# A change to a kernel

A Trainium2 kernel in raw Bass. Each change is traced through the code before it is run; then its result is given, and at the end why.

## The inputs

The reference program's inputs, by name, type and shape:

~~~text
x: float32 [4, 256, 128]
ctx_512: float32 [4, 1601, 64]
L0_xattn_Wk: float32 [128, 128]
L0_xattn_bk: float32 [128]
L0_xattn_Wq: float32 [128, 128]
L0_xattn_bq: float32 [128]
L0_xattn_Wv: float32 [128, 128]
L0_xattn_bv: float32 [128]
L0_xattn_Wck: float32 [64, 128]
L0_xattn_bck: float32 [128]
L0_xattn_Wcq: float32 [128, 128]
L0_xattn_bcq: float32 [128]
L0_xattn_Wcv: float32 [64, 128]
L0_xattn_bcv: float32 [128]
L0_xattn_Wp: float32 [128, 128]
L0_xattn_bp: float32 [128]
L0_ffn_router_w: float32 [8, 128]
L0_ffn_w_gate: float32 [8, 256, 128]
L0_ffn_w_up: float32 [8, 256, 128]
L0_ffn_w_down: float32 [8, 128, 256]
L1_xattn_Wq: float32 [128, 128]
L1_xattn_bq: float32 [128]
L1_xattn_Wk: float32 [64, 128]
L1_xattn_bk: float32 [128]
L1_xattn_Wv: float32 [64, 128]
L1_xattn_bv: float32 [128]
L1_ffn_w_gate: float32 [128, 8]
L1_ffn_w_noise: float32 [128, 8]
L1_ffn_Wd: float32 [8, 128, 64]
L1_ffn_bd: float32 [8, 64]
L1_ffn_Wu: float32 [8, 64, 128]
L1_ffn_bu: float32 [8, 128]
L2_xattn_ln1_g: float32 [128]
L2_xattn_ln1_b: float32 [128]
L2_xattn_ln2_g: float32 [128]
L2_xattn_ln2_b: float32 [128]
L2_xattn_a1_wq: float32 [16, 128, 32]
L2_xattn_a1_wk: float32 [16, 128, 32]
L2_xattn_a1_wv: float32 [16, 128, 32]
L2_xattn_a1_li1_w: float32 [512, 128]
L2_xattn_a1_li1_b: float32 [128]
L2_xattn_a1_lnx_g: float32 [128]
L2_xattn_a1_lnx_b: float32 [128]
L2_xattn_a1_lny_g: float32 [128]
L2_xattn_a1_lny_b: float32 [128]
L2_xattn_a1_ln3_g: float32 [128]
L2_xattn_a1_ln3_b: float32 [128]
L2_xattn_a1_li2_w: float32 [128, 512]
L2_xattn_a1_li2_b: float32 [512]
L2_xattn_a1_li3_w: float32 [512, 128]
L2_xattn_a1_li3_b: float32 [128]
L2_xattn_a2_wq: float32 [16, 128, 32]
L2_xattn_a2_wk: float32 [16, 64, 32]
L2_xattn_a2_wv: float32 [16, 64, 32]
L2_xattn_a2_li1_w: float32 [512, 128]
L2_xattn_a2_li1_b: float32 [128]
L2_xattn_a2_lnx_g: float32 [128]
L2_xattn_a2_lnx_b: float32 [128]
L2_xattn_a2_lny_g: float32 [64]
L2_xattn_a2_lny_b: float32 [64]
L2_xattn_a2_ln3_g: float32 [128]
L2_xattn_a2_ln3_b: float32 [128]
L2_xattn_a2_li2_w: float32 [128, 512]
L2_xattn_a2_li2_b: float32 [512]
L2_xattn_a2_li3_w: float32 [512, 128]
L2_xattn_a2_li3_b: float32 [128]
L2_ffn_W1: float32 [8, 128, 512]
L2_ffn_b1: float32 [8, 512]
L2_ffn_W2: float32 [8, 512, 128]
L2_ffn_b2: float32 [8, 128]
L2_ffn_Wr: float32 [128, 8]
L2_ffn_br: float32 [8]
L2_ffn_gamma: float32 [128]
L2_ffn_beta: float32 [128]
L3_xattn_Wq: float32 [128, 1024]
L3_xattn_Wk: float32 [64, 1024]
L3_xattn_Wv: float32 [64, 1024]
L3_xattn_Wo: float32 [1024, 128]
L3_xattn_bo: float32 [128]
L3_ffn_gate_w: float32 [8, 128]
L3_ffn_w1: float32 [8, 128, 512]
L3_ffn_w2: float32 [8, 512, 128]
~~~

## The kernel

This version passes the check below. Parts that the changes do not touch are left out, as marked.

~~~python
from contextlib import ExitStack, contextmanager
import concourse.bass as bass
from concourse import mybir
F32 = mybir.dt.float32
F32R = mybir.dt.float32r
ALU = mybir.AluOpType
ACT = mybir.ActivationFunctionType
AX = mybir.AxisListType
P = 128
B, T, C = 4, 256, 128
TC, CC = 1601, 64
KA = CC + 1
TCE = TC + 1
NT = B * T // P
QT = T // P
H = 16
E = 8
CT = -(-TC // P)
LAST = TC - (CT - 1) * P
EPS = 1e-5
LOWEST = -3.0e38
# ... lines 22 to 31 left out
    def __init__(self, eng, sem, base=0):
        self.eng, self.sem, self.base, self.n = eng, sem, base, 0
# ... lines 34 to 37 left out
class Space:
# ... lines 39 to 44 left out
    def __call__(self, name, shape, dt=F32):
        return self.es.enter_context(self.nc.sbuf_tensor(f"{self.name}_{name}", shape, dt))
def bcast(ap, shape):
    return ap.to_broadcast(shape)
def rows(dram, n=P):
    return dram.rearrange("(a n) -> a n", a=1).to_broadcast([n, dram.shape[0]])
def layernorm(nc, name, src, dst, gain=None, shift=None, width=C, groups=1, last=P):
# ... lines 52 to 104 left out
def transpose_tokens(nc, name, g, src, outs, width=C):
# ... lines 106 to 151 left out
def split_context(nc, name, g, ctx, src=None):
# ... lines 153 to 199 left out
def run_heads(eng, heads, step):
    def fixed(b, c):
        def at(d):
            i = b * heads + c + d
            return Head(i // heads, i % heads, i, i // 2, i % 2) if 0 <= i < B * heads else None
        return at
    def looped(b, k, c):
        def at(d):
            return Head(b, k * 2 + c + d, k * 2 + b * heads + c + d, k + (b * heads + c + d) // 2, (c + d) % 2)
        return at
    for c in (-2, -1):
        step(fixed(0, c))
    for b in range(B):
        for c in range(min(heads, 2)):
            step(fixed(b, c))
        if heads > 2:
            with eng.Fori(0, (heads - 4) // 2) as k:
                step(looped(b, k, 2))
                step(looped(b, k, 3))
            step(fixed(b, heads - 2))
            step(fixed(b, heads - 1))
    for c in range(2):
        step(fixed(B, c))
def after(eng, sem, n):
    if not isinstance(n, int) or n > 0:
        eng.wait_ge(sem, n)
def cross_attention(nc, name, g, ctx, w, normT, y, heads, D, scale, add, key_bias, query_bias):
    D1 = D + 1
    WD = w.shape[2]
# ... lines 229 to 233 left out
    with Space(nc, name) as sb:
        ws = sb("w", [P, heads, WD])
        WQ = D + KA + 1
        wqs = [sb(f"wq{s}", [P, WQ]) for s in range(2)]
        qT = [sb(f"qT{s}", [D, T]) for s in range(2)]
# ... lines 239 to 243 left out
        negm = [sb(f"negm{s}", [P, QT]) for s in range(2)]
        PT = [sb(f"PT{s}", [P, CT, T]) for s in range(2)]
        zT = [sb(f"zT{s}", [KA, T]) for s in range(2)]
        rl = [sb(f"rl{s}", [P, QT]) for s in range(2)]
        p_q, p_qk = g.bank[0][:, 0:T], g.bank[0][:, T:2 * T]
        p_m = g.bank[0][CC:KA, 0:T]
        p_s, p_st = [g.bank[2], g.bank[3]], [g.bank[4], g.bank[5]]
        p_z = [g.bank[6 + s][0:KA, 0:T] for s in range(2)]
        p_o = g.bank[1][:, 0:QT * D1].rearrange("p (a d) -> p a d", d=D1)
# ... lines 253 to 255 left out
        with stage(nc, name, *names) as (
# ... lines 257 to 264 left out
                def step(at):
                    q = at(2)
                    if q:
                        after(pool, qk_mm, q.i - 1)
                        nc.gpsimd.tensor_copy(wqs[q.u][:], ws[:, bass.ds(q.h, 1), 0:WQ].rearrange("p a d -> p (a d)")).then_inc(w_set, 1)
                run_heads(pool, heads, step)
            @block.tensor
            def _(pe):
                pe.wait_ge(w_in, 16)
                def step(at):
# ... lines 275 to 302 left out
                    for j in range(NJ):
# ... lines 304 to 316 left out
                        if o and j == 2:
# ... lines 318 to 320 left out
                            for a in range(QT):
                                mm = nc.tensor.matmul(p_o[:, a, :], zT[o.u][:, a * P:(a + 1) * P],
# ... lines 323 to 331 left out
                    if f:
# ... lines 333 to 335 left out
                        for a in range(QT):
                            mm = nc.tensor.matmul(p_m[:, a * P:(a + 1) * P], negm[f.u][:, a:a + 1], g.ident[:], start=True, stop=True)
# ... lines 338 to 343 left out
            def _(act):
                def step(at):
                    q, m = at(2), at(0)
                    if m:
                        after(act, z_mm, m.i - 1)
                        for n in range(NG):
                            act.wait_ge(st_mm, m.i * NG + n + 1)
                            k = min(2, CT - 2 * n)
                            r = P if k == 2 else LAST
                            nc.scalar.activation(PT[m.u][0:r, 2 * n:2 * n + k, :].rearrange("p t q -> p (t q)"),
                                                 p_st[n % 2][0:r, 0:k * T], ACT.Exp, scale=scale).then_inc(exp_done, 1)
                    if q:
                        act.wait_ge(qk_mm, q.i + 1)
                        after(act, st_mm, (q.i - 1) * NG)
                        for s in range(2):
                            nc.scalar.copy(q_hi[q.u][s * CC:(s + 1) * CC, :], p_qk[0:CC, :]).then_inc(q_hi_done, 1)
                run_heads(act, heads, step)
            @block.vector
            def _(dve):
                def step(at):
                    q, f, o = at(2), at(1), at(-2)
                    if o:
                        dve.wait_ge(z_mm, o.i + 1)
                        nc.vector.tensor_copy(zT[o.u][:], p_z[o.u]).then_inc(z_sb, 1)
                    for j in range(NJ):
                        if f:
                            dve.wait_ge(s_mm, f.i * NJ + j + 1)
                            nc.vector.tensor_reduce(mx[f.u][:, j:j + 1], p_s[j % 2][:, 0:CW[j % len(CW)]], AX.X,
                                                    ALU.max).then_inc(max_done, 1)
                        if q and j == 2:
                            dve.wait_ge(q_mm, q.i + 1)
                            if query_bias:
                                nc.vector.tensor_scalar(qT[q.u][:], p_q[0:D, :], wqs[q.u][0:D, D + KA:WQ], None, ALU.add).then_inc(q_sb, 1)
                            else:
                                nc.vector.tensor_copy(qT[q.u][:], p_q[0:D, :]).then_inc(q_sb, 1)
                        if o and j == 4:
                            dve.wait_ge(o_mm, o.i + 1)
                            nc.vector.reciprocal(rl[o.u][:], p_o[:, :, D]).then_inc(recip_done, 1)
                            dve.wait_ge(recip_done, o.i + 1)
                            for a in range(QT):
                                dst = y[:, o.b * QT + a, bass.ds(o.h * D, D)]
                                if add:
                                    ins = nc.vector.scalar_tensor_tensor(out=dst, in0=p_o[:, a, 0:D], scalar=rl[o.u][:, a:a + 1],
                                                                         in1=dst, op0=ALU.mult, op1=ALU.add)
                                else:
                                    ins = nc.vector.tensor_scalar(dst, p_o[:, a, 0:D], rl[o.u][:, a:a + 1], None, ALU.mult)
                            ins.then_inc(y_done, 1)
                        if q and key_bias and j == 5:
                            dve.wait_ge(qk_mm, q.i + 1)
                            nc.vector.tensor_copy(kb[q.u][CC:KA, :], p_qk[CC:KA, :]).then_inc(kb_done, 1)
                    if f:
                        dve.wait_ge(max_done, f.i * NJ + NJ)
                        nc.vector.tensor_reduce(negm[f.u][:], mx[f.u][:].rearrange("p (a c) -> p a c", a=QT), AX.X,
                                                ALU.max, negate=True).then_inc(negm_done, 1)
                        dve.wait_ge(m_mm, f.i + 1)
                        row = q_lo[f.u][CC:KA, :]
                        if key_bias:
                            dve.wait_ge(kb_done, f.i + 1)
                            nc.vector.tensor_tensor(top[CC:KA, :], p_m, kb[f.u][CC:KA, :], ALU.subtract).then_inc(top_done, 1)
                            dve.wait_ge(top_done, f.i + 1)
                            nc.vector.tensor_tensor(row, top[CC:KA, :], kb[f.u][CC:KA, :], ALU.add).then_inc(m_done, 1)
                        else:
                            nc.vector.tensor_copy(row, p_m).then_inc(m_done, 1)
                    if q:
                        dve.wait_ge(q_hi_done, 2 * q.i + 2)
                        nc.vector.tensor_tensor(q_lo[q.u][0:CC, :], p_qk[0:CC, :], q_hi[q.u][0:CC, :].bitcast(F32),
# ... lines 410 to 598 stand in the diff
                    i_ = p_s[n % 2][:, 0:H * D].rearrange("p (h d) -> p h d", d=D)
                    if bv is None:
# ... lines 601 to 645 stand in the diff
        def _(dve):
            nc.vector.tensor_tensor(dst[:], dst[:], src[:], ALU.add).then_inc(added, 1)
            dve.wait_ge(added, 1)
def linear(nc, name, g, srcT, kc, w, bias, dst):
    with Space(nc, name) as sb:
        ws = sb("w", [P, kc, C])
        bs = sb("b", [P, C])
        with stage(nc, name, "in_", "product", "used", "step") as (block, in_, product, used, step):
            @block.sync
            def _(sp):
                sp.dma_start(ws[:], w.rearrange("(k p) c -> p k c", p=P)).then_inc(in_, 16)
                sp.dma_start(bs[:], rows(bias)).then_inc(in_, 16)
            @block.tensor
            def _(pe):
                pe.wait_ge(in_, 32)
                for n in range(NT):
                    for k in range(kc):
                        mm = nc.tensor.matmul(g.bank[n // 4][:, n % 4 * P:(n % 4 + 1) * P], srcT[:, k, n * P:(n + 1) * P],
                                              ws[:, k, :], start=(k == 0), stop=(k == kc - 1))
                    if n % 4 == 3:
                        mm.then_inc(product, 1)
# ... lines 667 to 675 left out
def hidden(nc, name, g, srcT, w, bias, dstT, fc):
    with Space(nc, name) as sb:
        ws = sb("w", [P, fc * P])
        bs = sb("b", [P, fc])
        with stage(nc, name, "in_", "product", "done") as (block, in_, product, done):
            @block.sync
            def _(sp):
                sp.dma_start(ws[:], w).then_inc(in_, 16)
                sp.dma_start(bs[:], bias).then_inc(in_, 16)
# ... lines 685 to 694 left out
            def _(act):
                for n in range(2 * fc):
                    f, half = n // 2, n % 2
                    act.wait_ge(product, n + 1)
                    nc.scalar.activation(dstT[:, f, half * 512:half * 512 + 512], g.bank[n % 4][:], ACT.Gelu,
                                         bias=bs[:, f:f + 1]).then_inc(done, 1)
def experts(nc, name, g, srcT, w1, b1, w2, wts, dst, kind, FC, FP=P):
# ... lines 702 to 706 left out
    with Space(nc, name) as sb:
# ... lines 708 to 714 left out
        with stage(nc, name, "w_in0", "w_in1", "up_mm", "up_free", "gate_done", "h_done", "down_mm", "down_free") as (
                block, w_in0, w_in1, up_mm, up_free, gate_done, h_done, down_mm, down_free):
            w_in = [w_in0, w_in1]
# ... lines 718 to 729 left out
            def _(pe):
                pe.sem_inc(down_mm, 2)
                with pe.Fori(0, E // 2) as k:
                    for u in range(2):
                        e = k * 2 + u
                        pe.wait_ge(w_in[u], (k + 1) * NW)
                        for n in range(NH):
# ... lines 737 to 740 left out
                            mm = nc.tensor.matmul(p_up[s][0:FP, :], w1s[u][:, f * FP:(f + 1) * FP], x, start=True, stop=True)
# ... lines 742 to 959 left out
def expert_choice(nc, name, g, srcT, wr, wts, keep):
    with Space(nc, name) as sb:
# ... lines 962 to 967 left out
        before = sb("before", [P, QT, T])
# ... lines 969 to 971 left out
        with stage(nc, name, "in_", "logits", "exp_in", "exp_out", "made", "wide", "spread", "compared", "step") as (
# ... lines 973 to 983 left out
            def _(pe):
# ... lines 985 to 988 left out
                for b in range(B):
                    pe.wait_ge(wide_done, b + 1)
                    for e in range(E):
# ... lines 992 to 994 left out
                        for a in range(QT):
                            mm = nc.tensor.matmul(g.bank[1 + i % 4][:, a * P:(a + 1) * P], prw[:, b % 2, e, a, :], g.ident[:],
# ... lines 997 to 1009 left out
            def _(dve):
# ... lines 1011 to 1028 left out
                for b in range(B):
# ... lines 1030 to 1040 left out
                    dve.sem_inc(made, 1)
# ... lines 1042 to 1055 left out
def build(nc, a, out, sublayers=8):
    with ExitStack() as es:
        def sb(name, shape):
            return es.enter_context(nc.sbuf_tensor(name, shape, F32))
        g = Global()
        g.bank = [es.enter_context(nc.psum_tensor(f"bank{i}", [P, 512], F32)) for i in range(8)]
        g.ident = sb("ident", [P, P])
# ... lines 1063 to 1067 left out
        with stage(nc, "start", "in_", "made") as (block, in_, made):
# ... lines 1069 to 1073 left out
            def _(pool):
                nc.gpsimd.memset(g.ident[:], 0.0).then_inc(made, 1)
                pool.wait_ge(made, 1)
                nc.gpsimd.affine_select(out=g.ident[:], in_=g.ident[:], compare_op=ALU.not_equal, fill=1.0, base=0,
                                        pattern=[[-1, P]], channel_multiplier=1).then_inc(made, 1)
                pool.wait_ge(made, 2)
        g.ctx = Context(lambda n, shape, dt: es.enter_context(nc.sbuf_tensor(n, shape, dt)))
# ... lines 1081 to 1083 left out
            transpose_tokens(nc, name + "_xnT", g, xn, [(xnT, None, None)])
        def cross(name, w, y, heads, D, scale, add, key_bias, bq=True):
            cross_attention(nc, name + "cross", g, g.ctx, w, xnT, y, heads, D, scale, add, key_bias, bq)
        def l0_attention():
            normed("l0a")
# ... lines 1089 to 1095 stand in the diff
                linear(nc, "l0out", g, yT, 1, a["L0_xattn_Wp"], a["L0_xattn_bp"], x)
        def l0_ffn():
            normed("l0f")
            router(nc, "l0router", g, "mixer", xnT, a["l0_wr"], wts)
            experts(nc, "l0experts", g, xnT, a["l0_w1"], None, a["l0_w2"], wts, x, "silu", 2)
        def l1_attention():
            normed("l1a")
            cross("l1", a["l1_wc"], x, 1, C, 1.0, True, True)
# ... lines 1104 to 1114 left out
        def l2_attention():
            W = H * 32
            with Space(nc, "l2a") as s:
                x1 = s("x1", [P, NT, C])
                r = s("r", [P, NT, C])
                layernorm(nc, "l2_ln0", x[:], xn[:])
                layernorm(nc, "l2_ln1", xn[:], x1[:], a["L2_xattn_ln1_g"], a["L2_xattn_ln1_b"])
                layernorm(nc, "l2_a1ln", x1[:], xn[:])
                with Space(nc, "l2a1") as s1:
                    kvn = s1("kvn", [P, 1, B * T])
# ... lines 1125 to 1131 stand in the diff
                layernorm(nc, "l2_ln2", r[:], x1[:], a["L2_xattn_ln2_g"], a["L2_xattn_ln2_b"])
                layernorm(nc, "l2_a2ln", x1[:], xn[:])
                transpose_tokens(nc, "l2_a2T", g, xn, [(xnT, a["L2_xattn_a2_lnx_g"], a["L2_xattn_a2_lnx_b"])])
                context_norm(nc, "l2ctx", g.ctx, a["ctx_512"], a["L2_xattn_a2_lny_g"], a["L2_xattn_a2_lny_b"])
                split_context(nc, "l2split", g, g.ctx)
                with Space(nc, "l2a2") as s1:
                    y = s1("y", [P, NT, W])
                    cross("l2", a["l2_wc"], y, H, 32, 32 ** -0.5, False, False, bq=False)
# ... lines 1140 to 1163 left out
        def l3_attention():
            normed("l3a")
            with Space(nc, "l3a") as s:
                y = s("y", [P, NT, H * 64])
                split_context(nc, "l3split", g, g.ctx, a["ctx_512"])
                cross("l3", a["l3_wc"], y, H, 64, 64 ** -0.5, False, False, bq=False)
                yT = s("yT", [P, 8, B * T])
                transpose_tokens(nc, "l3yT", g, y, [(yT, None, None)], width=H * 64)
# ... lines 1172 to 1179 left out
            @block.sync
            def _(sp):
                sp.dma_start(xv(out), x[:]).then_inc(stored, 16)
                sp.wait_ge(stored, 16)
# ... lines 1184 to 1195 stand in the diff
        w[:, :, 0:D] = wq.reshape(C, n, D)
        w[0:D, :, D:D + CC] = wk.reshape(CC, n, D).transpose(2, 1, 0)
        w[0:D, :, D + CC] = bk.reshape(n, D).T
        w[0:D, :, D + KA] = bq.reshape(n, D).T
        w[0:CC, :, D + KA + 1:-1] = wv.reshape(CC, n, D)
        w[CC, :, D + KA + 1:-1] = bv.reshape(n, D)
        w[CC, :, -1] = 1.0
        return w
    def down(w, FP):
        return w.reshape(E, -1, FP, C).transpose(0, 2, 1, 3).reshape(E, FP, -1)
# ... lines 1206 to 1213 stand in the diff
    a["l0_w1"] = np.concatenate([f("L0_ffn_w_gate").transpose(0, 2, 1), f("L0_ffn_w_up").transpose(0, 2, 1)], 2)
    a["l0_w2"] = down(f("L0_ffn_w_down").transpose(0, 2, 1), P)
    a["l1_wc"] = cross(f("L1_xattn_Wq"), f("L1_xattn_bq"), f("L1_xattn_Wk"), f("L1_xattn_bk"),
                       f("L1_xattn_Wv"), f("L1_xattn_bv"), C)
# ... lines 1218 to 1223 stand in the diff
        a[p + "li2_bT"] = f(p + "li2_b").reshape(4, P).T
    a["l2_b1"] = f("L2_ffn_b1").reshape(E, 4, P).transpose(0, 2, 1)
    a["l2_w2"] = down(f("L2_ffn_W2"), P)
    a["l3_wc"] = cross(f("L3_xattn_Wq"), zero(H * 64), f("L3_xattn_Wk"), zero(H * 64),
                       f("L3_xattn_Wv"), zero(H * 64), 64)
    a["l3_wr"] = f("L3_ffn_gate_w").T
    a["l3_w2"] = down(f("L3_ffn_w2"), P)
    return {n: np.ascontiguousarray(w) for n, w in a.items()}
SUBLAYERS = 8
def kernel(**inputs):
    import numpy as np
# ... lines 1235 to 1243 left out
~~~

## The check

Each version is built for the chip and then run in the instruction-level simulator with its race detector on. The run must end, and the outputs must be finite and agree with the reference within bounds. A version can fail by a data race, a semaphore race, a deadlock, NaN or inf, wrong values, a read of memory that it has not written, or a refusal by the build. The simulator fills memory that was never written with NaN and refuses most reads of bytes that still belong to an earlier tile.

## Change 1, to the kernel above

~~~diff
--- before.py
+++ after.py
@@ -410,189 +410,198 @@
                                                 ALU.subtract).then_inc(q_lo_done, 1)
                 run_heads(dve, heads, step)
                 dve.wait_ge(y_done, B * heads)
-def self_attention(nc, name, g, wq, wk, bq, bk, wv, bv, qsrcT, kvsrcT, y, D, scale, causal):
+def self_attention(nc, name, g, wqk, bqk, wv, bv, qsrcT, kvsrcT, y, D, scale, causal):
     D1 = D + 1
     DP = 32
-    KM = DP + 1
-    NHEAD = 64 if bq is not None else 32
+    R = 3 * DP
     with Space(nc, name) as sb:
         wvs = sb("wv", [C, H * D])
         bvs = sb("bv", [P, H * D]) if bv is not None else None
+        bs = sb("b", [R, H, 2]) if bqk is not None else None
+        ws = sb("w", [C, H, 2, DP])
         V = sb("V", [P, NT, H, D1])
-        ones = sb("ones", [P, 1])
-        mask = sb("mask", [P, QT, T]) if causal else None
-        sm = sb("masked", [P, QT, T]) if causal else None
-        wqs = [sb(f"wq{s}", [C, DP]) for s in range(2)]
-        wks = [sb(f"wk{s}", [C, DP]) for s in range(2)]
-        bs = [sb(f"b{s}", [DP, 2]) for s in range(2)] if bq is not None else None
-        qT = [sb(f"qT{s}", [KM, T]) for s in range(2)]
-        kT = [sb(f"kT{s}", [KM, T]) for s in range(2)]
+        sums = sb("sums", [P, D1])
+        mask = sb("mask", [P, 2, P]) if causal else None
+        mask_r = sb("mask_r", [P, 2, P], F32R) if causal else None
+        ident_r = sb("ident_r", [P, P], F32R) if causal else None
+        wst = [sb(f"wst{s}", [C, 2, 3, DP]) for s in range(2)]
+        vst = [sb(f"vst{s}", [P, QT, D1]) for s in range(2)]
+        qst = [sb(f"qst{s}", [R + 1, T], F32R) for s in range(2)]
+        kst = [sb(f"kst{s}", [R + 1, T], F32R) for s in range(2)]
         negm = [sb(f"negm{s}", [P, QT]) for s in range(2)]
         PT = [sb(f"PT{s}", [P, QT, T]) for s in range(2)]
-        PD = [sb(f"PD{s}", [P, QT, P]) for s in range(2)]
+        PM = [sb(f"PM{s}", [P, T + P]) for s in range(2)] if not causal else None
+        PS = [sb(f"PS{s}", [P, T]) for s in range(2)] if not causal else None
+        zT = [sb(f"zT{s}", [D1, T]) for s in range(2)]
         rl = [sb(f"rl{s}", [P, QT]) for s in range(2)]
-        p_qk, p_m = g.bank[0], g.bank[1]
-        p_s, p_st, p_o = [g.bank[2], g.bank[3]], [g.bank[4], g.bank[5]], [g.bank[6], g.bank[7]]
-        names = ["wv_in", "head_in0", "head_in1", "consts", "select_begun", "v_mm", "v_sb", "qk_mm", "qk_sb", "s_mm", "masked", "s_read",
-                 "negm_done", "m_mm", "q_final", "st_mm", "exp_done", "diag_done", "pv_mm", "recip_done", "out_free", "head_begun"]
+        p_qk = [g.bank[0][0:R, 0:T], g.bank[0][0:R, T:2 * T]]
+        p_m = g.bank[1][64:65, 0:T]
+        p_o = g.bank[1][:, T:T + QT * D1].rearrange("p (a d) -> p a d", d=D1)
+        p_s, p_st = [g.bank[2], g.bank[3]], [g.bank[4], g.bank[5]]
+        p_z = [g.bank[6 + s][0:D1, 0:T] for s in range(2)]
+        names = ["w_in", "consts", "v_mm", "v_sb", "w_set", "v_set", "waits_taken", "qk_mm", "hi_done", "lo_done", "s_mm",
+                 "negm_done", "m_mm", "m_done", "st_mm", "exp_done", "select_done", "z_mm", "z_sb", "o_mm", "recip_done", "y_done"]
         with stage(nc, name, *names) as (
-                block, wv_in, head_in0, head_in1, consts, select_begun, v_mm, v_sb, qk_mm, qk_sb, s_mm, masked, s_read, negm_done,
-                m_mm, q_final, st_mm, exp_done, diag_done, pv_mm, recip_done, out_free, head_begun):
-            head_in = [head_in0, head_in1]
-            def pipeline(eng, step):
-                step(-1, 1, 0)
-                step(0, 0, 0)
-                with eng.Fori(0, (H - 2) // 2) as k:
-                    step(k * 2 + 1, 1, k + 1, True)
-                    step(k * 2 + 2, 0, k + 1, True)
-                step(H - 1, 1, H // 2)
-                step(H, 0, (H + 1) // 2)
-            def fronts(h, inner):
-                return inner or h + 1 < H
-            def mids(h, inner):
-                return inner or 0 <= h < H
-            def backs(h, inner):
-                return inner or 1 <= h
+                block, w_in, consts, v_mm, v_sb, w_set, v_set, waits_taken, qk_mm, hi_done, lo_done, s_mm,
+                negm_done, m_mm, m_done, st_mm, exp_done, select_done, z_mm, z_sb, o_mm, recip_done, y_done):
+            W_IN = 32 + 16 * (bv is not None) + 16 * (bqk is not None)
             @block.sync
             def _(sp):
-                sp.dma_start(wvs[:], wv).then_inc(wv_in, 16)
+                sp.dma_start(wvs[:], wv).then_inc(w_in, 16)
+                sp.dma_start(ws[:], wqk).then_inc(w_in, 16)
                 if bv is not None:
-                    sp.dma_start(bvs[:], rows(bv)).then_inc(wv_in, 16)
-                with sp.Fori(0, B) as b:
-                    def load(h, u):
-                        i = b * H + h
-                        if isinstance(h, int) and h < 2:
-                            sp.wait_ge(qk_sb, b * H)
-                        else:
-                            sp.wait_ge(qk_sb, i - 1)
-                        sp.dma_start(wqs[u][:], wq[bass.ds(h, 1), :, :].rearrange("a k t -> (a k) t")).then_inc(head_in[u], 16)
-                        sp.dma_start(wks[u][:], wk[bass.ds(h, 1), :, :].rearrange("a k t -> (a k) t")).then_inc(head_in[u], 16)
-                        if bq is not None:
-                            sp.dma_start(bs[u][:, 0:1], bq[bass.ds(h, 1), :, :].rearrange("a k t -> (a k) t")).then_inc(head_in[u], 16)
-                            sp.dma_start(bs[u][:, 1:2], bk[bass.ds(h, 1), :, :].rearrange("a k t -> (a k) t")).then_inc(head_in[u], 16)
-                    load(0, 0)
-                    load(1, 1)
-                    with sp.Fori(0, (H - 2) // 2) as k:
-                        load(k * 2 + 2, 0)
-                        load(k * 2 + 3, 1)
+                    sp.dma_start(bvs[:], rows(bv)).then_inc(w_in, 16)
+                if bqk is not None:
+                    sp.dma_start(bs[:], bqk).then_inc(w_in, 16)
             @block.gpsimd
             def _(pool):
+                nc.gpsimd.memset(sums[:, 0:D], 0.0).then_inc(consts, 1)
+                pool.wait_ge(consts, 1)
+                nc.gpsimd.memset(sums[:, D:D1], 1.0).then_inc(consts, 1)
+                pool.wait_ge(consts, 2)
                 if causal:
-                    nc.gpsimd.memset(mask[:], 0.0).then_inc(masked, 1)
-                    pool.wait_ge(masked, 1)
-                    nc.gpsimd.affine_select(out=mask[:], in_=mask[:], compare_op=ALU.is_ge, fill=LOWEST, base=0,
-                                            pattern=[[P, QT], [-1, T]], channel_multiplier=1).then_inc(consts, 1)
-                with pool.Fori(0, B) as b:
-                    def step(h, u, pair, inner=False):
-                        if not mids(h, inner):
-                            return
-                        i = b * H + h
-                        pool.wait_ge(exp_done, i + 1)
-                        if inner or h >= 2:
-                            pool.wait_ge(pv_mm, i - 1)
-                        pool.sem_inc(select_begun, 1)
-                        for a in range(QT):
-                            ins = nc.gpsimd.affine_select(out=PD[u][:, a, :], in_=PT[u][:, a, a * P:(a + 1) * P],
-                                                          compare_op=ALU.is_ge if causal else ALU.is_gt, fill=0.0, base=0,
-                                                          pattern=[[1 if causal else -1, P]],
-                                                          channel_multiplier=-1 if causal else 1)
-                        ins.then_inc(diag_done, 1)
-                    pipeline(pool, step)
+                    nc.gpsimd.memset(mask[:], 0.0).then_inc(consts, 1)
+                    pool.wait_ge(consts, 3)
+                    for k, sign in ((0, 1), (1, -1)):
+                        nc.gpsimd.affine_select(out=mask[:, k, :], in_=mask[:, k, :], compare_op=ALU.is_ge, fill=-1e30, base=0,
+                                                pattern=[[-sign, P]], channel_multiplier=sign).then_inc(consts, 1)
+                        pool.wait_ge(consts, 4 + k)
+                    nc.gpsimd.tensor_copy(mask_r[:], mask[:]).then_inc(consts, 1)
+                    pool.wait_ge(consts, 6)
+                    nc.gpsimd.tensor_copy(ident_r[:], g.ident[:]).then_inc(consts, 1)
+                    pool.wait_ge(consts, 7)
+                pool.wait_ge(w_in, W_IN)
+                pool.wait_ge(v_sb, NT)
+                def step(at):
+                    q, m, v = at(2), at(0), at(-1)
+                    if q:
+                        after(pool, qk_mm, q.i - 1)
+                        for k in range(2):
+                            nc.gpsimd.tensor_copy(wst[q.u][:, k, :, :], ws[:, bass.ds(q.h, 1), k, :].to_broadcast([C, 3, DP]))\
+                                .then_inc(w_set, 1)
+                    if m:
+                        after(pool, z_mm, m.i - 1)
+                        nc.gpsimd.tensor_copy(vst[m.u][:], V[:, m.b * QT:(m.b + 1) * QT, bass.ds(m.h, 1), :]
+                                              .rearrange("p t a d -> p t (a d)")).then_inc(v_set, 1)
+                        if not causal:
+                            pool.wait_ge(exp_done, m.i + 1)
+                            nc.gpsimd.tensor_tensor(PS[m.u][:], PT[m.u][:, 0, :], PT[m.u][:, 1, :], ALU.add).then_inc(select_done, 1)
+                            nc.gpsimd.affine_select(out=PM[m.u][:, 0:T], in_=PT[m.u][:, 1, :], compare_op=ALU.is_gt, fill=0.0, base=P,
+                                                    pattern=[[-1, T]], channel_multiplier=1).then_inc(select_done, 1)
+                            nc.gpsimd.affine_select(out=PM[m.u][:, T:T + P], in_=PT[m.u][:, 0, 0:P], compare_op=ALU.is_gt, fill=0.0,
+                                                    base=0, pattern=[[-1, P]], channel_multiplier=1).then_inc(select_done, 1)
+                run_heads(pool, H, step)
             @block.tensor
             def _(pe):
-                pe.wait_ge(wv_in, 16 if bv is None else 32)
+                pe.wait_ge(w_in, W_IN)
                 for n in range(NT):
                     if n >= 2:
                         pe.wait_ge(v_sb, n - 1)
                     nc.tensor.matmul(p_s[n % 2][:, 0:H * D], kvsrcT[:, 0, n * P:(n + 1) * P], wvs[:],
                                      start=True, stop=True).then_inc(v_mm, 1)
-                pe.wait_ge(v_sb, NT)
-                pe.wait_ge(consts, 4 if causal else 3)
-                with pe.Fori(0, B) as b:
-                    def step(h, u, pair, inner=False):
-                        i = b * H + h
-                        sf, f = (u + 1) % 2, i + 1
-                        front, mid, back = fronts(h, inner), mids(h, inner), backs(h, inner)
-                        if front:
-                            pe.wait_ge(head_in[sf], (b * (H // 2) + pair + 1) * NHEAD)
-                            pe.wait_ge(qk_sb, f if inner or h >= 0 else b * H)
-                            pe.sem_inc(head_begun, 1)
-                            nc.tensor.matmul(p_qk[0:DP, 0:T], wqs[sf][:], qsrcT[:, 0, bass.ds(b * T, T)], start=True, stop=True)
-                            nc.tensor.matmul(p_qk[0:DP, T:2 * T], wks[sf][:], kvsrcT[:, 0, bass.ds(b * T, T)],
-                                             start=True, stop=True).then_inc(qk_mm, 1)
-                        if mid:
-                            pe.wait_ge(q_final, i + 1)
-                            if inner or h >= 2:
-                                pe.wait_ge(exp_done, i - 1)
-                            for t in range(QT):
-                                q0 = t * P if causal else 0
-                                mm = nc.tensor.matmul(p_st[u][:, t * T + q0:(t + 1) * T], kT[u][:, t * P:(t + 1) * P],
-                                                      qT[u][:, q0:T], start=True, stop=True)
-                            mm.then_inc(st_mm, 1)
-                        if front:
-                            pe.wait_ge(qk_sb, f + 1)
-                            if inner or h >= 1:
-                                pe.wait_ge(s_read, f - 1)
-                            for a in range(QT):
-                                mm = nc.tensor.matmul(p_s[sf][:, a * T:(a + 1) * T], qT[sf][0:DP, a * P:(a + 1) * P],
-                                                      kT[sf][0:DP, :], start=True, stop=True)
-                            mm.then_inc(s_mm, 1)
-                        if back:
-                            k, hk = i - 1, h - 1
-                            pe.wait_ge(diag_done, k + 1)
-                            pe.wait_ge(exp_done, k + 1)
-                            pe.wait_ge(out_free, k + 1)
-                            def block_(a, lhsT, t, first=False, last=False):
-                                w = D1 if causal else D
-                                return nc.tensor.matmul(p_o[sf][:, a * D1:a * D1 + w], lhsT,
-                                                        V[:, bass.ds(b * QT + t, 1), bass.ds(hk, 1), 0:w].rearrange("p a h d -> p (a h d)"),
-                                                        start=first, stop=last, skip_group_check=True)
+                pe.wait_ge(v_sb, NT + 2)
+                pe.wait_ge(consts, 7 if causal else 2)
+                def step(at):
+                    q, f, m, v, o = at(2), at(1), at(0), at(-1), at(-2)
+                    if f:
+                        pe.wait_ge(lo_done, 2 * f.i + 2)
+                        after(pe, negm_done, f.i - 1)
+                        pe.sem_inc(waits_taken, 1)
+                        for a in range(QT):
+                            w = (a + 1) * P if causal else T
+                            out = p_s[f.u][:, a * T:a * T + w]
+                            mm = nc.tensor.matmul(out, qst[f.u][0:R, a * P:(a + 1) * P], kst[f.u][0:R, 0:w],
+                                                  start=True, stop=not causal)
                             if causal:
-                                block_(0, PD[sf][:, 0, :], 0, first=True, last=True)
-                                block_(1, PT[sf][:, 0, P:T], 0)
-                                mm = block_(1, PD[sf][:, 1, :], 1, last=True)
-                            else:
-                                block_(0, PD[sf][:, 0, :], 0, first=True)
-                                block_(0, PT[sf][:, 1, 0:P], 1, last=True)
-                                block_(1, PD[sf][:, 1, :], 1, last=True)
-                                for a in range(QT):
-                                    for t in range(QT):
-                                        mm = nc.tensor.matmul(p_o[sf][:, a * D1 + D:(a + 1) * D1], PT[sf][:, t, a * P:(a + 1) * P],
-                                                              ones[:], start=False, stop=(t == QT - 1), skip_group_check=True)
-                            mm.then_inc(pv_mm, 1)
-                        if front:
-                            pe.wait_ge(negm_done, f + 1)
-                            for a in range(QT):
-                                mm = nc.tensor.matmul(p_m[DP:KM, a * P:(a + 1) * P], negm[sf][:, a:a + 1], g.ident[:],
-                                                      start=True, stop=True)
-                            mm.then_inc(m_mm, 1)
-                    pipeline(pe, step)
+                                mm = nc.tensor.matmul(out[:, a * P:w], ident_r[:], mask_r[:, 0, :], start=False, stop=True,
+                                                      skip_group_check=True)
+                        mm.then_inc(s_mm, 1)
+                    if m:
+                        pe.wait_ge(m_done, m.i + 1)
+                        after(pe, exp_done, m.i - 1)
+                        pe.sem_inc(waits_taken, 1)
+                        for t in range(QT):
+                            q0 = t * P if causal else 0
+                            out = p_st[m.u][:, t * T + q0:(t + 1) * T]
+                            mm = nc.tensor.matmul(out, kst[m.u][:, t * P:(t + 1) * P], qst[m.u][:, q0:T], start=True, stop=not causal)
+                            if causal:
+                                mm = nc.tensor.matmul(out[:, 0:P], ident_r[:], mask_r[:, 1, :], start=False, stop=True,
+                                                      skip_group_check=True)
+                        mm.then_inc(st_mm, 1)
+                    if q:
+                        pe.wait_ge(w_set, 2 * q.i + 2)
+                        after(pe, lo_done, 2 * q.i)
+                        pe.sem_inc(waits_taken, 1)
+                        for k, src in ((0, qsrcT), (1, kvsrcT)):
+                            mm = nc.tensor.matmul(p_qk[k], wst[q.u][:, k, :, :].rearrange("p r d -> p (r d)"),
+                                                  src[:, 0, q.b * T:(q.b + 1) * T], start=True, stop=True)
+                        mm.then_inc(qk_mm, 1)
+                    if v:
+                        pe.wait_ge(v_set, v.i + 1)
+                        pe.wait_ge(exp_done, v.i + 1)
+                        if not causal:
+                            pe.wait_ge(select_done, 3 * v.i + 3)
+                        after(pe, z_sb, v.i - 1)
+                        pe.sem_inc(waits_taken, 1)
+                        z = p_z[v.u]
+                        if causal:
+                            nc.tensor.matmul(z, vst[v.u][:, 0, :], PT[v.u][:, 0, :], start=True, stop=False, skip_group_check=True)
+                            mm = nc.tensor.matmul(z[:, P:T], vst[v.u][:, 1, :], PT[v.u][:, 1, P:T], start=False, stop=True,
+                                                  skip_group_check=True)
+                        else:
+                            nc.tensor.matmul(z, sums[:], PS[v.u][:], start=True, stop=False, skip_group_check=True)
+                            nc.tensor.matmul(z, vst[v.u][:, 1, :], PM[v.u][:, 0:T], start=False, stop=False, skip_group_check=True)
+                            mm = nc.tensor.matmul(z[:, 0:P], vst[v.u][:, 0, :], PM[v.u][:, T:T + P], start=False, stop=True,
+                                                  skip_group_check=True)
+                        mm.then_inc(z_mm, 1)
+                    if o:
+                        pe.wait_ge(z_sb, o.i + 1)
+                        after(pe, y_done, o.i)
+                        if m:
+                            pe.wait_ge(m_done, m.i + 1)
+                        pe.sem_inc(waits_taken, 1)
+                        for a in range(QT):
+                            mm = nc.tensor.transpose(p_o[:, a, :], zT[o.u][:, a * P:(a + 1) * P], g.ident[0:D1, 0:D1])
+                        mm.then_inc(o_mm, 1)
+                    if f:
+                        pe.wait_ge(negm_done, f.i + 1)
+                        if o:
+                            pe.wait_ge(y_done, o.i + 1)
+                        pe.sem_inc(waits_taken, 1)
+                        for a in range(QT):
+                            mm = nc.tensor.matmul(p_m[:, a * P:(a + 1) * P], negm[f.u][:, a:a + 1], g.ident[:], start=True, stop=True)
+                        mm.then_inc(m_mm, 1)
+                run_heads(pe, H, step)
             @block.scalar
             def _(act):
-                with act.Fori(0, B) as b:
-                    def step(h, u, pair, inner=False):
-                        i = b * H + h
-                        if not mids(h, inner):
-                            return
-                        if inner or h >= 2:
-                            act.wait_ge(pv_mm, i - 1)
-                        act.wait_ge(st_mm, i + 1)
-                        if causal:
-                            nc.scalar.activation(PT[u][:, 0, :], p_st[u][:, 0:T], ACT.Exp, scale=scale)
-                            ins = nc.scalar.activation(PT[u][:, 1, P:T], p_st[u][:, T + P:2 * T], ACT.Exp, scale=scale)
+                act.wait_ge(w_in, W_IN)
+                def step(at):
+                    q, m = at(2), at(0)
+                    if m:
+                        act.wait_ge(st_mm, m.i + 1)
+                        after(act, z_mm, m.i - 1)
+                        if not causal:
+                            after(act, select_done, 3 * (m.i - 1))
+                            nc.scalar.activation(PT[m.u][:].rearrange("p t q -> p (t q)"), p_st[m.u][:], ACT.Exp, scale=scale)\
+                                .then_inc(exp_done, 1)
                         else:
-                            ins = nc.scalar.activation(PT[u][:].rearrange("p t q -> p (t q)"), p_st[u][:], ACT.Exp, scale=scale)
-                        ins.then_inc(exp_done, 1)
-                    pipeline(act, step)
+                            nc.scalar.activation(PT[m.u][:, 0, :], p_st[m.u][:, 0:T], ACT.Exp, scale=scale)
+                            nc.scalar.activation(PT[m.u][:, 1, P:T], p_st[m.u][:, T + P:2 * T], ACT.Exp, scale=scale)\
+                                .then_inc(exp_done, 1)
+                    if q:
+                        act.wait_ge(qk_mm, q.i + 1)
+                        after(act, st_mm, q.i - 1)
+                        for k, dst in ((0, qst), (1, kst)):
+                            if bqk is None:
+                                nc.scalar.copy(dst[q.u][0:R, :], p_qk[k]).then_inc(hi_done, 1)
+                            else:
+                                nc.scalar.activation(dst[q.u][0:R, :], p_qk[k], ACT.Identity,
+                                                     bias=bs[:, bass.ds(q.h, 1), k]).then_inc(hi_done, 1)
+                run_heads(act, H, step)
             @block.vector
             def _(dve):
-                for s in range(2):
-                    nc.vector.memset(kT[s][DP:KM, :], 1.0).then_inc(consts, 1)
-                nc.vector.memset(V[:, :, :, D:D1], 1.0)
-                nc.vector.memset(ones[:], 1.0).then_inc(consts, 1)
-                dve.sem_inc(out_free, 2)
-                dve.wait_ge(consts, 4 if causal else 3)
-                dve.wait_ge(wv_in, 16 if bv is None else 32)
+                nc.vector.memset(V[:, :, :, D:D1], 1.0 if causal else 0.0)
+                dve.wait_ge(w_in, W_IN)
                 for n in range(NT):
                     dve.wait_ge(v_mm, n + 1)
                     o = V[:, n, :, 0:D]
@@ -601,45 +610,44 @@
                         nc.vector.tensor_copy(o, i_).then_inc(v_sb, 1)
                     else:
                         nc.vector.tensor_tensor(o, i_, bvs[:].rearrange("p (h d) -> p h d", d=D), ALU.add).then_inc(v_sb, 1)
-                with dve.Fori(0, B) as b:
-                    def step(h, u, pair, inner=False):
-                        i = b * H + h
-                        sf, f = (u + 1) % 2, i + 1
-                        if fronts(h, inner):
-                            dve.wait_ge(qk_mm, f + 1)
-                            if inner or h >= 1:
-                                dve.wait_ge(st_mm, f - 1)
-                            if bq is None:
-                                nc.vector.tensor_copy(qT[sf][0:DP, :], p_qk[0:DP, 0:T])
-                                nc.vector.tensor_copy(kT[sf][0:DP, :], p_qk[0:DP, T:2 * T]).then_inc(qk_sb, 1)
+                for s in range(2):
+                    nc.vector.memset(kst[s][R:R + 1, :].bitcast(F32), 1.0).then_inc(v_sb, 1)
+                def step(at):
+                    q, f, o = at(2), at(1), at(-2)
+                    if o:
+                        dve.wait_ge(z_mm, o.i + 1)
+                        nc.vector.tensor_copy(zT[o.u][:], p_z[o.u]).then_inc(z_sb, 1)
+                    if f:
+                        dve.wait_ge(s_mm, f.i + 1)
+                        if causal:
+                            nc.vector.tensor_reduce(negm[f.u][:, 0:1], p_s[f.u][:, 0:P], AX.X, ALU.max, negate=True)
+                            nc.vector.tensor_reduce(negm[f.u][:, 1:2], p_s[f.u][:, T:2 * T], AX.X, ALU.max,
+                                                    negate=True).then_inc(negm_done, 1)
+                        else:
+                            nc.vector.tensor_reduce(negm[f.u][:], p_s[f.u][:].rearrange("p (a t) -> p a t", t=T), AX.X,
+                                                    ALU.max, negate=True).then_inc(negm_done, 1)
+                    if o:
+                        dve.wait_ge(o_mm, o.i + 1)
+                        nc.vector.reciprocal(rl[o.u][:], p_o[:, :, D]).then_inc(recip_done, 1)
+                        dve.wait_ge(recip_done, o.i + 1)
+                        dst = y[:, o.b * QT:(o.b + 1) * QT, bass.ds(o.h * D, D)]
+                        nc.vector.tensor_tensor(dst, p_o[:, :, 0:D], rl[o.u][:].rearrange("p (a d) -> p a d", d=1).to_broadcast([P, QT, D]),
+                                                ALU.mult).then_inc(y_done, 1)
+                    if f:
+                        dve.wait_ge(m_mm, f.i + 1)
+                        nc.vector.tensor_copy(qst[f.u][R:R + 1, :], p_m).then_inc(m_done, 1)
+                    if q:
+                        for k, dst, blk in ((0, qst, slice(DP, 2 * DP)), (1, kst, slice(2 * DP, R))):
+                            dve.wait_ge(hi_done, 2 * q.i + k + 1)
+                            hi = dst[q.u][blk, :].bitcast(F32)
+                            if bqk is None:
+                                nc.vector.tensor_tensor(dst[q.u][blk, :], p_qk[k][blk, :], hi, ALU.subtract).then_inc(lo_done, 1)
                             else:
-                                nc.vector.tensor_scalar(qT[sf][0:DP, :], p_qk[0:DP, 0:T], bs[sf][:, 0:1], None, ALU.add)
-                                nc.vector.tensor_scalar(kT[sf][0:DP, :], p_qk[0:DP, T:2 * T], bs[sf][:, 1:2], None,
-                                                        ALU.add).then_inc(qk_sb, 1)
-                            dve.wait_ge(s_mm, f + 1)
-                            if causal:
-                                nc.vector.tensor_tensor(sm[:], p_s[sf][:].rearrange("p (a t) -> p a t", t=T), mask[:],
-                                                        ALU.add).then_inc(s_read, 1)
-                                dve.wait_ge(s_read, f + 1)
-                                nc.vector.tensor_reduce(negm[sf][:], sm[:], AX.X, ALU.max, negate=True).then_inc(negm_done, 1)
-                            else:
-                                nc.vector.tensor_reduce(negm[sf][:], p_s[sf][:].rearrange("p (a t) -> p a t", t=T), AX.X,
-                                                        ALU.max, negate=True).then_inc(negm_done, 1)
-                                dve.wait_ge(negm_done, f + 1)
-                                dve.sem_inc(s_read, 1)
-                            dve.wait_ge(m_mm, f + 1)
-                            nc.vector.tensor_copy(qT[sf][DP:KM, :], p_m[DP:KM, 0:T]).then_inc(q_final, 1)
-                        if backs(h, inner):
-                            k, hk = i - 1, h - 1
-                            o = p_o[sf][:, 0:QT * D1].rearrange("p (a d) -> p a d", d=D1)
-                            dve.wait_ge(pv_mm, k + 1)
-                            nc.vector.reciprocal(rl[sf][:], o[:, :, D]).then_inc(recip_done, 1)
-                            dve.wait_ge(recip_done, k + 1)
-                            for a in range(QT):
-                                dst = y[:, bass.ds(b * QT + a, 1), bass.ds(hk * D, D)].rearrange("p a d -> p (a d)")
-                                ins = nc.vector.tensor_scalar(dst, o[:, a, 0:D], rl[sf][:, a:a + 1], None, ALU.mult)
-                            ins.then_inc(out_free, 1)
-                    pipeline(dve, step)
+                                nc.vector.scalar_tensor_tensor(out=dst[q.u][blk, :], in0=p_qk[k][blk, :],
+                                                               scalar=bs[blk, bass.ds(q.h, 1), k], in1=hi,
+                                                               op0=ALU.add, op1=ALU.subtract).then_inc(lo_done, 1)
+                run_heads(dve, H, step)
+                dve.wait_ge(y_done, B * H)
 def add_tokens(nc, name, dst, src):
     with stage(nc, name, "added") as (block, added):
         @block.vector
@@ -1089,7 +1097,7 @@
             with Space(nc, "l0a") as s:
                 y = s("y", [P, NT, C])
                 yT = s("yT", [P, 1, B * T])
-                self_attention(nc, "l0self", g, a["l0_wq"], a["l0_wk"], a["l0_bq"], a["l0_bk"], a["L0_xattn_Wv"], a["L0_xattn_bv"],
+                self_attention(nc, "l0self", g, a["l0_wqk"], a["l0_bqk"], a["L0_xattn_Wv"], a["L0_xattn_bv"],
                                xnT, xnT, y, C // H, (C // H) ** -0.5, True)
                 cross("l0", a["l0_wc"], y, H, C // H, (C // H) ** -0.5, True, True)
                 transpose_tokens(nc, "l0yT", g, y, [(yT, None, None)])
@@ -1125,7 +1133,7 @@
                     y = s1("y", [P, NT, W])
                     transpose_tokens(nc, "l2_a1T", g, xn, [(xnT, a["L2_xattn_a1_lnx_g"], a["L2_xattn_a1_lnx_b"]),
                                                            (kvn, a["L2_xattn_a1_lny_g"], a["L2_xattn_a1_lny_b"])])
-                    self_attention(nc, "l2self", g, a["L2_xattn_a1_wq"], a["L2_xattn_a1_wk"], None, None, a["l2_a1_wv"], None,
+                    self_attention(nc, "l2self", g, a["l2_wqk"], None, a["l2_a1_wv"], None,
                                    xnT, kvn, y, 32, 32 ** -0.5, False)
                     after_attention("l2a1o", s1, x1, r, y, "L2_xattn_a1_")
                 add_tokens(nc, "l2_add1", r, x1)
@@ -1184,12 +1192,9 @@
 def layout(v, np):
     def f(n):
         return np.asarray(v[n], np.float32)
-    def heads(w, D, pad=None):
-        w = w.reshape(w.shape[0], -1, D).transpose(1, 0, 2)
-        return np.pad(w, ((0, 0), (0, 0), (0, (pad or D) - D)))
-    def col(b, D, pad=None):
-        b = b.reshape(-1, D, 1)
-        return np.pad(b, ((0, 0), (0, (pad or D) - D), (0, 0)))
+    def pairs(wq, wk):
+        w = np.stack([wq.reshape(len(wq), H, -1), wk.reshape(len(wk), H, -1)], 2)
+        return np.pad(w, ((0, 0), (0, 0), (0, 0), (0, 32 - w.shape[3])))
     def cross(wq, bq, wk, bk, wv, bv, D):
         n = wq.shape[1] // D
         w = np.zeros((P, n, D + KA + 1 + D + 1), np.float32)
@@ -1206,8 +1211,8 @@
     zero = lambda n: np.zeros(n, np.float32)
     a = {n: f(n) for n in v if v[n] is not None}
     D = C // H
-    a["l0_wq"], a["l0_wk"] = heads(f("L0_xattn_Wq"), D, 32), heads(f("L0_xattn_Wk"), D, 32)
-    a["l0_bq"], a["l0_bk"] = col(f("L0_xattn_bq"), D, 32), col(f("L0_xattn_bk"), D, 32)
+    a["l0_wqk"] = pairs(f("L0_xattn_Wq"), f("L0_xattn_Wk"))
+    a["l0_bqk"] = np.tile(pairs(f("L0_xattn_bq")[None], f("L0_xattn_bk")[None])[0].transpose(2, 0, 1), (3, 1, 1))
     a["l0_wc"] = cross(f("L0_xattn_Wcq"), f("L0_xattn_bcq"), f("L0_xattn_Wck"), f("L0_xattn_bck"),
                        f("L0_xattn_Wcv"), f("L0_xattn_bcv"), D)
     a["l0_wr"] = f("L0_ffn_router_w").T
@@ -1218,6 +1223,7 @@
     a["l1_b1"] = f("L1_ffn_bd").reshape(E, 64, 1)
     a["l2_a1_wv"] = f("L2_xattn_a1_wv").transpose(1, 0, 2).reshape(C, -1)
     flat = lambda n: f(n).transpose(1, 0, 2).reshape(f(n).shape[1], -1)
+    a["l2_wqk"] = pairs(flat("L2_xattn_a1_wq"), flat("L2_xattn_a1_wk"))
     a["l2_wc"] = cross(flat("L2_xattn_a2_wq"), zero(H * 32), flat("L2_xattn_a2_wk"), zero(H * 32),
                        flat("L2_xattn_a2_wv"), zero(H * 32), 32)
     for p in ("L2_xattn_a1_", "L2_xattn_a2_"):
~~~

### Trace

1. Hunks in order.
- `self_attention` signature and tiles: packed `ws`/`bs`, F32R `qst`/`kst` [97,256], `wst`, `vst`, `PM`, `PS`, `sums`, `zT`. Banks: 0 `p_qk`, 1 `p_m` and `p_o`, 2/3 `p_s`, 4/5 `p_st`, 6/7 `p_z`.
- Sync: one load per weight on `w_in`; the per-head loads and the `qk_sb` waits go.
- Pool: constants, weight replication, V staging, non-causal selects.
- PE: split-precision scores, mask by matmul, transposed z, transpose into `p_o`.
- ACT: exp, plus the high parts from `p_qk`.
- DVE: z copy, maxima, output, row 96, low parts.
- Callers and `layout`: `pairs`, `l0_wqk`, `l0_bqk`, `l2_wqk`.

2. Host shapes. `pairs` gives [C,16,2,32], which matches `ws`. For the bias, [16,2,32] transposed by (2,0,1) is [32,16,2]; tiled by three it is [96,16,2], which matches `bs`. Head size 8 is padded with zeros to 32, so padded score rows add 0.

3. Initial counts. `W_IN` is 64 for l0 (four DMAs) and 32 for l2. Every consumer waits for the full total, so shared DMA increments do no harm. Causal `consts`: 1, 2, 3, 4, 5, 6, 7; PE waits for 7. `v_sb` reaches 8 from the V copies and 10 with the two `kst` row memsets; PE waits `NT + 2` = 10. V's last column is set by an earlier DVE instruction than the copies Pool waits for, on a strict FIFO queue.

4. Arithmetic. Are the cross terms right? `qst` blocks are hi, lo, hi; `kst` blocks are hi, hi, lo, giving hi·hi + lo·hi + hi·lo. Row 96 is -max against 1. Any rounding of that row cancels in the ratio. The causal masks keep p >= i for queries on partitions and i >= p for keys on partitions, as required. Non-causal, `PM` keeps keys greater than the query, with `base=P` for key block 1, and `sums`×`PS` puts the sum over all keys in column D while V's own column is 0. This is the old result.

5. PSUM accumulation. `p_s` opens with `start=True` and the mask adds with `start=False`. The `a=1` start clears the bank's bits only after the last `a=0` matmul, and data stays, so values hold. The first matmul lacks `skip_group_check` and the second has it; how such a group is closed is not shown. In z, one start precedes the narrower adds, correct in both modes.

6. Slot reuse. `wst[q.u]` waits `qk_mm >= q.i-1`: head 2 needs 1, so head 0 has been consumed. `qst[q.u]` waits `st_mm >= q.i-1`: head 2 needs head 0's scores finished, after its `s_mm`. `PT` waits `z_mm >= m.i-1` and, non-causal, `select_done >= 3(m.i-1)`; for head 2 that is 3, all selects of head 0. `vst`, `PM`, `PS` wait for `z_mm`; `p_z` for `z_sb`; `p_s` for `negm_done`. Each index is one pair back. The last head, 63, uses the same forms.

7. Deadlock? At c=-2, q=0: Pool fills `wst`, PE emits `qk_mm`=1, ACT gives `hi_done`=2, DVE gives `lo_done`=2. At c=-1, PE's f=0 needs `lo_done`=2; DVE's `negm_done` then releases `m_mm`. PE issues head 1's q product before waiting on `negm_done`. In a middle step c=20, PE needs `m_done`=21 from DVE's previous step, `exp_done`=20 from ACT's previous step, and `z_sb`=19, which DVE issues first. `y_done`=19 follows `o_mm`=19. No cycle appears. At c=65 only o=63 remains and `y_done` reaches 64.

8. Bank 1. `p_m` lies at partition 64 and `p_o` spans all partitions, so both use quadrant 2. PE writes `p_o` only after `m_done >= m.i+1`, and `p_m` only after `y_done >= o.i+1`. Disjoint columns do not matter here because those waits separate the engines.

9. Bank 0 between PE and the readers: `after(pe, lo_done, 2 * q.i)` waits for all low parts of the previous head, and each follows its high part. Closed for PE.

10. Bank 0 between ACT and DVE. `p_qk` is `g.bank[0][0:R, 0:T]` and `g.bank[0][0:R, T:2 * T]`, so both halves share one bank. ACT reads `p_qk[0]`, increments `hi_done` to 2q+1, and goes straight on to `p_qk[1]`, partitions 0 to 95. DVE's first trip waits only `hi_done, 2 * q.i + k + 1` = 2q+1, then reads `p_qk[0][32:64]`. For q=0: ACT's second read needs only `qk_mm`=1 and no DVE count; DVE's first read needs only `hi_done`=1. Nothing orders the two reads, and both touch bank 0, quadrant 1. Does a read against a read matter? The Trainium skill's PSUM page says ScalarE and VectorE reads on one bank and quadrant raise `PSUM_COLLISION`, disjoint columns included, with wrong data. The k=1 trip waits for 2q+2 and is clear.

11. Comparison with `cross_attention`: its low part waits `q_hi_done, 2 * q.i + 2`, after both ACT copies; its early `kb` read is on partition 64, quadrant 2, away from ACT's 0 to 63. The new intermediate wait has no such separation.

12. Remaining operands. The lo instructions take one PSUM and one SBUF tensor, with the scalar in the same quadrant. Pool touches no PSUM. The F32 memset through bitcast fills row 96 before PE's wait for 10. The fp32 transposes land in fp32 PSUM. The base SBUF total cannot be formed; growth is a few KiB.

13. Weighing. Values, counts and reuse hold. The open place is the unordered ACT and DVE reads of bank 0, met at the first head of the first self-attention, where DVE is normally already waiting. Whether the detector counts two reads as a bank conflict is the uncertainty; by the chip's rule it does. The forecast is a PSUM bank conflict.

Verdict before the run: it fails with a data race (chance of passing: 45 in 100).

### Result

The version failed with a data race.

~~~text
PsumBankConflict: PSUM bank conflict (core 0): DVE READ(bank0) and the earlier Activation READ(bank0) both use PSUM bank 0, partitions 32-63, and nothing orders them: the earlier instruction is Activation instruction #35 and engine DVE is only synchronized with Activation instructions through #34.
Prior Instruction I-1834 : ACT Activation out=[dt.float32r@l0self_kst0_set:[[256, 96], [1, 256]]] in=[dt.float32@bank0_set+256:[[512, 96], [1, 256]], dt.float32@l0self_b_set+1:[[32, 96], [2, 1]], 1, 0] func=ActivationFunctionType.Identity  update:S[l0self_hi_done]++1
Current Instruction I-2235 : DVE TensorScalarPtr wait:S[l0self_hi_done]>=1 out=[dt.float32r@l0self_qst0_set+8192:[[256, 32], [1, 256]]] in=[dt.float32@bank0_set+16384:[[512, 32], [1, 256]], dt.float32@l0self_b_set+1024:[[32, 32], [2, 1]], dt.float32@l0self_qst0_set+8192:[[256, 32], [1, 256]]] op0=AluOpType.add reverse0=False op1=AluOpType.subtract reverse1=False apply_transpose=False is_tensor_scalar_addr=False is_scalar_tensor_tensor=True is_tensor_tensor_scan=False negate_second_output=False  update:S[l0self_lo_done]++1
~~~

## Why change 1 failed

Another version passed the same check. Against the failing version (the hunks that bear on the fault; 3 others are left out):

~~~diff
--- before.py
+++ after.py
@@ -637,8 +638,8 @@
                         dve.wait_ge(m_mm, f.i + 1)
                         nc.vector.tensor_copy(qst[f.u][R:R + 1, :], p_m).then_inc(m_done, 1)
                     if q:
+                        dve.wait_ge(hi_done, 2 * q.i + 2)
                         for k, dst, blk in ((0, qst, slice(DP, 2 * DP)), (1, kst, slice(2 * DP, R))):
-                            dve.wait_ge(hi_done, 2 * q.i + k + 1)
                             hi = dst[q.u][blk, :].bitcast(F32)
                             if bqk is None:
                                 nc.vector.tensor_tensor(dst[q.u][blk, :], p_qk[k][blk, :], hi, ALU.subtract).then_inc(lo_done, 1)
~~~

ACT copies both halves of `p_qk` in one loop, `p_qk = [g.bank[0][0:R, 0:T], g.bank[0][0:R, T:2 * T]]`. With `T` 256 both halves lie in bank 0, and `R` 96 covers quadrants 0 to 2. Each copy increments `hi_done`.

DVE's first trip waits `hi_done, 2 * q.i + k + 1`, which is 1 for head 0. That covers only the copy into `qst`. DVE then reads `p_qk[0]` on partitions 32-63, while ACT's second copy (I-1834, into `l0self_kst0`) may still read partitions 0-95 of the same bank. ACT's second copy waits for nothing from DVE, so I-2235 and I-1834 are unordered, as the message says. Columns differ, but the bank and quadrant are the same.

The rule is in both the message and the Trainium skill's PSUM page: two engines on one bank and quadrant collide, ScalarE read with VectorE read included.

Hoisting `dve.wait_ge(hi_done, 2 * q.i + 2)` above the loop removes it. Both ACT reads have then completed, so this is a cure. The three other hunks are not printed here, and the failing version with only this wait was not run.

A chip would be harmed: that page measures an error status and mostly wrong data for colliding reads. This kernel was not run on a chip.

The trace in hindsight. The forecast was right. Step 10 decided it: count 1, bank 0, quadrant 1, ACT's second copy, the very pair reported. Step 11 rightly found that `cross_attention` waits `q_hi_done, 2 * q.i + 2`, which protects its low part.

Step 12 is false at "growth is a few KiB". For l2 the printed tiles add 13460 bytes per partition and drop 2564, a net 10896 bytes before any padding; for l0 a few KiB is right. The space sum stayed open there.

The result settles step 13's doubt: the checker does count two reads. It also shows that the build took the mixed `skip_group_check` pair of step 5. Step 13's "normally already waiting" was a guess about timing.

To carry over. When work on one PSUM bank is split between ACT and DVE, check that each DVE read is ordered before or after every ACT access to that bank and quadrant, not just the access that produced its operand; two reads of disjoint columns still collide.
